# A change to a kernel

A Trainium2 kernel in raw Bass. Each change is traced through the code before it is run; then its result is given, and at the end why.

## The inputs

From the reference program:

~~~python
kernel_name = 'mk_adaln_attn_ffn_d1_seqx_r8_685fd6'
~~~

The reference program's inputs, by name, type and shape:

~~~text
x: float32 [128, 32, 256]
cond_2048: float32 [128, 256]
L0_cond_W_ih: float32 [256, 768]
L0_cond_W_hh: float32 [256, 768]
L0_cond_b_ih: float32 [768]
L0_cond_b_hh: float32 [768]
L0_attn_Wq: float32 [256, 256]
L0_attn_bq: float32 [256]
L0_attn_Wk: float32 [256, 256]
L0_attn_bk: float32 [256]
L0_attn_Wv: float32 [256, 256]
L0_attn_bv: float32 [256]
L0_attn_Wo: float32 [256, 256]
L0_attn_bo: float32 [256]
L0_cond2_coupling: float32 [256, 256]
L0_cond2_bias: float32 [256]
L0_ffn_w_gate: float32 [832, 256]
L0_ffn_w_up: float32 [832, 256]
L0_ffn_w_down: float32 [256, 832]
~~~

## The kernel

This version passes the check below. Parts that the changes do not touch are left out, as marked.

~~~python
import math
from contextlib import ExitStack
import concourse.bass as bass
from concourse import mybir
F32 = mybir.dt.float32
BF16 = mybir.dt.bfloat16
FP16 = mybir.dt.float16
F32R = mybir.dt.float32r
ALU = mybir.AluOpType
ACT = mybir.ActivationFunctionType
X = mybir.AxisListType.X
T = 32
B = 128
NI = 832
NK = 7
DT = 0.01
EPSILON = 0.08
ALPHA = 0.7
BETA = 0.8
CLAMP = 20.0
HALF = 1536.0
MAGIC = 12582912.0 + 0x6600
TINY = 1e-5
def bulk_units():
    first = [("gi", 0, m) for m in range(6)]
    at_step = []
    for t in range(T):
        n, i = divmod(t, 2)
        here = [("gi", n + 1, 3 * i + m) for m in range(3)] if n < 15 else []
        here += [("qk", n - 1, 2 * i + m) for m in range(2)] if n > 0 else []
        at_step.append(here)
    last = [("qk", 15, i) for i in range(4)]
    number = {u: i for i, u in enumerate(first + sum(at_step, []) + last)}
    return first, at_step, last, number
def build(nc, xT, condT, wih, whh, bih, bhh, wq, wk, wv, wo, bqkvo, coupT, cbias, wgT, wuT, wdT, out):
    c = DT / 2
    K1 = EPSILON * c
    A = K1 * BETA
    SH = ALPHA / BETA
    n2 = 1 - A + A * A
    n3 = 1 - 2 * A * n2
    U = 3 / K1
# ... lines 43 to 50 left out
    with ExitStack() as ctx:
        def sb(name, shape, dt=F32):
            return ctx.enter_context(nc.sbuf_tensor(name, shape, dt))
        def sem(name):
            return ctx.enter_context(nc.semaphore(name))
        PS = ctx.enter_context(nc.psum_tensor("PS", [128, 8, 512], F32))
# ... lines 57 to 67 left out
        ba = sb("ba", [128, 4, 2])
# ... lines 69 to 71 left out
        ones = sb("ones", [128, 128])
        wsum = sb("wsum", [128, 4])
        wmean = sb("wmean", [128, 4])
        wscale = sb("wscale", [128, 4])
        mag = sb("mag", [128, 2])
        big = sb("big", [128, 8256])
        kp = lambda d: d.rearrange("(k p) n -> p k n", p=128)
        halves = lambda a: a.rearrange("p (k n) -> p k n", k=2)
        two = lambda a: a.rearrange("p (m n) -> p m n", m=2)
        raw = lambda a: a.bitcast(F32R)
# ... lines 82 to 94 left out
        gi = big[:, 0:3072].rearrange("p (r m n) -> p r m n", r=2, m=6)
        g_r, g_u, g_az, g_z, g_o, g_zh, g_h0, g_h1 = (big[:, 3072 + 256 * i:3328 + 256 * i] for i in range(8))
        g_h = [two(g_h0), two(g_h1)]
        wih_hi, wih_lo = (halves(part[:, 1536 * i:1536 * (i + 1)]) for i in range(2))
        wqk_hi, wqk_lo = (part[:, 3072 + 1024 * i:4096 + 1024 * i].rearrange("p (w k n) -> p w k n", w=2, k=2)
                          for i in range(2))
        x_hi, x_lo = ([halves(part[:, at + 512 * r:at + 512 * (r + 1)]) for r in range(2)] for at in (5120, 6144))
        h_hi, h_lo = ([halves(part[:, at + 512 * r:at + 512 * (r + 1)]) for r in range(2)] for at in (7168, 8192))
        hb = h_s[:, :, :].rearrange("p k (b t) -> p k b t", t=T)
        PR, PN, PZ = PS[:, 0, 0:256], PS[:, 1, 0:256], PS[:, 2, 0:256]
        cut = lambda at, n: halves(part[:, at:at + n])
        v_hi, v_lo = ([cut(at, 1024), cut(at + 2048, 1024)] for at in (0, 1024))
        wv_hi, wv_lo, wo_hi, wo_lo = cut(5120, 512), cut(5632, 512), cut(8192, 512), cut(8704, 512)
        f_hi, f_lo = ([a] * 7 + [b] for a, b in ((cut(6144, 1024), v_hi[0]), (cut(7168, 1024), v_lo[0])))
        Vs = [big[:, 1024 * r:1024 * (r + 1)].rearrange("p (g n) -> p g n", g=4) for r in range(2)]
        PT = [big[:, 2048 + 2048 * r:4096 + 2048 * r].rearrange("p (u n) -> p u n", u=16) for r in range(2)]
        Sc, Sm, Ee, Pn = (big[:, 6144 + 512 * i:6656 + 512 * i].rearrange("p (u n) -> p u n", u=16)
                          for i in range(4))
        mx, sm, ri = (big[:, 8192 + 16 * i:8208 + 16 * i] for i in range(3))
        feats = [PS[:, 5:7, :]] * 7 + [PS[:, 3:5, :]]
        bc = lambda v: v.rearrange("p (u o) -> p u o", o=1).broadcast_to([128, 16, 32])
        quads = [slice(32 * j, 32 * j + 32) for j in range(4)]
        unit = lambda g, hd: (hd % 2) * 8 + g * 2 + hd // 2
        out_bank = lambda i, m: {(5, 1): 2, (6, 1): 0, (7, 0): 1, (7, 1): 2}.get((i, m), 7)
        pos = [0]
        h_all = flat(h_s[:, :, :])
        areas = [h_all[:, 2240:4096], h_all[:, 5888:8192], flat(q_s[:, :, :]), big[:, :]]
        def take(n):
            if pos[0] + n > areas[0].shape[1]:
                areas.pop(0)
                pos[0] = 0
            at = pos[0]
            pos[0] += n
            return areas[0][:, at:at + n]
        coupU = halves(take(512))
        id_q1, id_s2, id_z3 = (take(128) for _ in range(3))
        qn = [take(256) for _ in range(2)]
        pn = [take(256) for _ in range(2)]
        qs = [take(256) for _ in range(3)]
# ... lines 134 to 139 left out
        hf = take(NK * 128)
# ... lines 141 to 162 left out
        ld_whh = [sem(f"ld_whh{i}") for i in range(3)]
        ld_x0 = [sem("ld_x0a"), sem("ld_x0b")]
        ld_x = [None] + [sem(f"ld_x{n}") for n in range(1, 8)]
        ld_b, ld_cond, ld_ba, ld_wqk, ld_wv, ld_cb = (
            sem(n) for n in ("ld_b", "ld_cond", "ld_ba", "ld_wqk", "ld_wv", "ld_cb"))
        ld_wo, ld_coup, ld_wd = sem("ld_wo"), sem("ld_coup"), sem("ld_wd")
        ld_w = [sem("ld_wg"), sem("ld_wu")]
        s_const = sem("s_const")
        s_bg, s_wih, s_wqk, s_x1 = sem("s_bg"), sem("s_wih"), sem("s_wqk"), sem("s_x1")
        s_xhi, s_xlo = sem("s_xhi"), sem("s_xlo")
        s_r, s_n, s_z = sem("s_r"), sem("s_n"), sem("s_z")
        s_ar, s_u, s_v, s_az, s_a, s_h = (sem(n) for n in ("s_ar", "s_u", "s_v", "s_az", "s_a", "s_h"))
        s_sr, s_tn, s_sz, s_so = sem("s_sr"), sem("s_tn"), sem("s_sz"), sem("s_so")
        s_hi, s_hb, s_hlo, s_hlo31 = sem("s_hi"), sem("s_hb"), sem("s_hlo"), sem("s_hlo31")
        s_bulk, s_gi, s_qk, s_qka = sem("s_bulk"), sem("s_gi"), sem("s_qk"), sem("s_qka")
        s_wv, s_vs0, s_wo, s_zero, s_vhi, s_split = (
            sem(n) for n in ("s_wv", "s_vs0", "s_wo", "s_zero", "s_vhi", "s_split"))
        s_S, s_Vp, s_pv, s_o = sem("s_S"), sem("s_Vp"), sem("s_pv"), sem("s_o")
        s_V, s_sc, s_e, s_fhi = sem("s_V"), sem("s_sc"), sem("s_e"), sem("s_fhi")
        s_mx, s_sm, s_sum, s_ri, s_P, s_PT, s_F, s_add = (
            sem(n) for n in ("s_mx", "s_sm", "s_sum", "s_ri", "s_P", "s_PT", "s_F", "s_add"))
        s_wz, s_abs, s_wsum, s_wmean, s_wrec, s_wrnd, s_wtop, s_wq, s_wd = (
            sem(n) for n in ("s_wz", "s_abs", "s_wsum", "s_wmean", "s_wrec", "s_wrnd", "s_wtop", "s_wq", "s_wd"))
        s_q0, s_cb, s_mag, s_cp = sem("s_q0"), sem("s_cb"), sem("s_mag"), sem("s_cp")
        s_x1t, s_x1k, s_dr = sem("s_x1t"), sem("s_x1k"), sem("s_dr")
        s_th, s_sq, s_w, s_ps, s_next, s_seed = (sem(n) for n in ("s_th", "s_sq", "s_w", "s_ps", "s_next", "s_seed"))
        s_t3, s_t4, s_p, s_q = (sem(n) for n in ("s_t3", "s_t4", "s_p", "s_q"))
        s_u3, s_uz, s_v1, s_W3, s_WZ, s_dq, s_t1, s_t2 = (
            sem(n) for n in ("s_u3", "s_uz", "s_v1", "s_W3", "s_WZ", "s_dq", "s_t1", "s_t2"))
        s_turnq, s_turnqi, s_gate, s_up, s_turnh, s_down = (
            sem(n) for n in ("s_turnq", "s_turnqi", "s_gate", "s_up", "s_turnh", "s_down"))
        s_red, s_tq, s_s1, s_hN, s_mxh, s_thh, s_s2, s_osc, s_out, s_wvec = (
# ... lines 195 to 200 left out
        def slot_free(e, u):
            if number[u] >= 5:
                kind, a, b = numbered[number[u] - 5]
                if kind == "gi":
                    e.wait_ge(s_gi, 6 * a + b + 1)
                else:
                    e.wait_ge(s_qk, 4 * a + b + 1)
        bulk_bank = lambda u: PS[:, 3 + number[u] % 5, 0:256]
        def sync(sp):
# ... lines 210 to 224 left out
            sp.dma_start(wcut(whh_s, 1), wcut(kp(whh), 1)).then_inc(ld_whh[1], 16)
            sp.dma_start(ba[:, :, :], bqkvo).then_inc(ld_ba, 16)
            for i, w in enumerate((wq, wk)):
                sp.dma_start(wqk_s[:, i], kp(w)).then_inc(ld_wqk, 16)
# ... lines 229 to 251 left out
        def tensor(pe):
            def bulk_unit(u):
# ... lines 254 to 280 left out
                r.then_inc(s_bulk, 1)
            def keep_warm(bank, n):
                for i in range(n):
                    pe.matmul(PS[:, bank, 0:128], ones[:, :], ones[:, :], start=True, stop=True)
# ... lines 285 to 324 left out
            def scores(i):
                if i:
                    pe.wait_ge(s_sc, i)
                else:
                    pe.wait_ge(s_qk, 61)
                    pe.wait_ge(s_qka, 3)
                for g in range(4):
                    for kk in range(2):
                        for j in range(4):
                            at = (4 * i + g) * 128 + 32 * j
                            for a in (0, 64):
                                r = pe.matmul(PS[quads[j], a // 64, (2 * g + kk) * 32:(2 * g + kk + 1) * 32],
                                              q_s[a:a + 64, kk, at:at + 32], k_s[a:a + 64, kk, at:at + 32],
                                              start=True, stop=True)
                r.then_inc(s_S, 1)
            def values(i, hf):
                hi, lo = v_hi[i % 2], v_lo[i % 2]
                if (i, hf) == (0, 0):
                    pe.wait_ge(s_wv, 2)
                    pe.wait_ge(s_vs0, 1)
                    pe.wait_ge(s_qka, 1)
                elif hf == 0:
                    pe.wait_ge(s_split, i)
                if (i, hf) != (0, 0):
                    pe.wait_ge(s_V, 2 * i + hf)
                for g in (2 * hf, 2 * hf + 1):
                    at = slice(g * 128, (g + 1) * 128)
                    passes = [(hi[:, k, at], w[:, k, :]) for w in (wv_lo, wv_hi) for k in range(2)]
                    passes += [(lo[:, k, at], wv_hi[:, k, :]) for k in range(2)]
                    for n, (x, w) in enumerate(passes):
                        if (i, g, n) == (0, 0, 4):
                            pe.wait_ge(s_vs0, 2)
                        r = pe.matmul(PS[:, 4, (g % 2) * 256:(g % 2) * 256 + 256], raw(x), raw(w), start=n == 0,
                                      stop=n == 5)
                r.then_inc(s_Vp, 1)
            def feats_of(i):
                pe.wait_ge(s_V, 2 * i + 2)
                if i == 7:
                    pe.wait_ge(s_sc, 8)
                elif i:
                    pe.wait_ge(s_F, 2 * i)
                pe.wait_ge(s_PT, i + 1)
                for g in range(4):
                    for hd in range(4):
                        a = 64 * (hd % 2)
                        r = pe.matmul(feats[i][a:a + 64, hd // 2, g * 128:(g + 1) * 128], Vs[i % 2][:, g, hd * 64:(hd + 1) * 64],
                                      PT[i % 2][:, unit(g, hd), :], start=True, stop=True)
                r.then_inc(s_pv, 1)
            def weight_sum(w):
                pe.wait_ge(s_abs, w + 1)
                pe.matmul(PS[:, 7, w:w + 1], ones[:, :], wsum[:, w:w + 1], start=True, stop=True).then_inc(s_wsum, 1)
            def project(i, m):
                bank, ms = out_bank(i, m), slice(m * 128, (m + 1) * 128)
                if (i, m) == (0, 0):
                    pe.wait_ge(s_wo, 2)
                elif m == 0 and i in (3, 4, 5):
                    pe.wait_ge(s_wmean, i - 2)
                elif (i, m) == (6, 0):
                    pe.wait_ge(s_add, 11)
                elif (i, m) == (7, 1):
                    pe.wait_ge(s_add, 12)
                elif bank == 7:
                    pe.wait_ge(s_add, 2 * i + m)
                else:
                    pe.wait_ge(s_sc, 8)
                for k in range(2):
                    pe.wait_ge(s_F, 2 * i + k + 1)
                    passes = [(w[:, k, ms], x[:, k, :]) for w, x in ((wo_lo, f_hi[i]), (wo_hi, f_lo[i]), (wo_hi, f_hi[i]))]
                    for n, (w, x) in enumerate(passes):
                        r = pe.matmul(PS[:, bank, :], raw(w), raw(x), start=k == 0 and n == 0, stop=k == 1 and n == 2)
                r.then_inc(s_o, 1)
            for i in range(10):
                if i == 0:
                    values(0, 0)
                if i < 8:
                    scores(i)
                if 1 <= i < 8:
                    values(i, 0)
                if i == 8:
                    feats_of(7)
                if i >= 2:
                    if i in (5, 6, 7):
                        pe.wait_ge(s_add, 2 * (i - 2))
                        weight_sum(i - 5)
                    project(i - 2, 0)
# ... lines 410 to 413 left out
                if 1 <= i < 8:
                    feats_of(i - 1)
            def add(m, w, x):
                return pe.matmul(PS[:, m, 0:128], w, x, start=False, stop=True, skip_group_check=True)
            def coupled(slot, scale=None, x=None):
                for m in range(2):
                    pe.wait_ge(s_seed, 2 * slot + m + 1)
                    pe.wait_ge(s_th, 2 * slot + 1)
                    add(m, coupU[:, 0, m * 128:(m + 1) * 128], cm(th[slot % 2], 0))
                    pe.wait_ge(s_th, 2 * slot + 2)
                    r = add(m, coupU[:, 1, m * 128:(m + 1) * 128], cm(th[slot % 2], 1))
                    if x is not None:
                        r = add(m, scale, cm(x, m))
                    r.then_inc(s_ps, 1)
            pe.wait_ge(s_add, 13)
            keep_warm(7, 9)
            pe.wait_ge(s_cp, 4)
            for t in range(T):
                if t >= 1:
                    i = t - 1
                    if i:
                        pe.wait_ge(s_qiT, i)
                    for k in range(2):
                        pe.wait_ge(s_q, 2 * i + k + 1)
                        r = pe.transpose(cm(pq, k), cm(qn[t % 2], k), ident[:, :])
                    r.then_inc(s_turnq, 1)
                coupled(4 * t)
                if t == 0:
                    keep_warm(7, 3)
                if t >= 3:
                    i = t - 3
# ... lines 445 to 487 left out
                if t >= 2:
                    i = t - 2
                    if i == 0:
                        pe.wait_ge(s_add, 16)
                    else:
                        pe.wait_ge(s_x1k, i)
# ... lines 494 to 508 left out
            def turn_middle(i):
                pe.wait_ge(s_hqT, i)
                pe.wait_ge(s_hf, i + 1)
                for k in range(NK):
                    r = pe.transpose(ph[:, k * 128:(k + 1) * 128], low(hf[:, k * 128:(k + 1) * 128]), identh[:, :])
                r.then_inc(s_turnh, 1)
            def down(i, to=po):
                pe.wait_ge(s_hqT, i + 1)
                for k in range(NK):
                    r = pe.matmul(to, hqT[:, k, :], wd_q[:, k, :], start=k == 0, stop=k == NK - 1)
                r.then_inc(s_down, 1)
# ... lines 520 to 573 left out
        def scalar(ac):
            def gi_out(u):
                kind, n, m = u
                if n == 0 and m == 0:
                    ac.wait_ge(s_bg, 2)
                ac.wait_ge(s_bulk, number[u] + 1)
                ac.activation(gi[:, n % 2, m, :], bulk_bank(u), ACT.Identity, bias=bg[:, m:m + 1]).then_inc(s_gi, 1)
            ac.wait_ge(s_const, 1)
            ac.activation(wsum[:, 3:4], ones[:, 0:1], ACT.Sigmoid)
            for u in first:
                gi_out(u)
            for t in range(T):
# ... lines 586 to 598 left out
                ac.wait_ge(s_h, t + 1)
                ac.activation(raw(h_hi[t // 2 % 2][:, :, t % 2 * B:(t % 2 + 1) * B]), hn, ACT.Copy).then_inc(s_hi, 1)
            ac.wait_ge(s_const, 1)
            ac.activation(wsum[:, 3:4], ones[:, 0:1], ACT.Exp)
            ac.wait_ge(s_hb, T)
            ac.activation(raw(v_hi[0]), h_s[:, :, 0:512], ACT.Copy).then_inc(s_vs0, 1)
            for u in (last[0], last[2], last[3]):
                kind, j, i = u
                w, m = divmod(i, 2)
                dst = (q_s, k_s)[w][:, m, :].rearrange("p (b t) -> p t b", t=T)[:, 2 * j:2 * j + 2, :]
                ac.wait_ge(s_bulk, number[u] + 1)
                ac.activation(dst, bulk_bank(u).rearrange("p (t b) -> p t b", t=2), ACT.Identity,
                              bias=ba[:, w, m:m + 1]).then_inc(s_qka, 1)
            def keep_values(i, hf):
                if i >= 2 and hf == 0:
                    ac.wait_ge(s_pv, i - 1)
                ac.wait_ge(s_Vp, 2 * i + hf + 1)
                ac.activation(Vs[i % 2][:, 2 * hf:2 * hf + 2, :].rearrange("p g n -> p (g n)"), PS[:, 4, :],
                              ACT.Copy).then_inc(s_V, 1)
            def keep_scores(i):
                if i:
                    ac.wait_ge(s_sm, i)
                ac.wait_ge(s_S, i + 1)
                ac.activation(Sc.rearrange("p (r u) n -> p r (u n)", r=2), PS[:, 0:2, 0:256], ACT.Copy,
                              scale=0.5).then_inc(s_sc, 1)
            def keep_feats(i):
                if 0 < i < 7:
                    ac.wait_ge(s_o, 2 * i)
                ac.wait_ge(s_pv, i + 1)
                for kk in range(2):
                    ac.activation(raw(f_hi[i][:, kk, :]), feats[i][:, kk, :], ACT.Identity,
                                  bias=ba[:, 2, kk:kk + 1]).then_inc(s_fhi, 1)
            def weight_abs(w):
                ac.wait_ge(ld_wd if w == 2 else ld_w[w], 32 if w == 2 else 16)
                if w == 1:
                    ac.wait_ge(s_Vp, 8)
                if w == 2:
                    ac.wait_ge(s_wz, 1)
                    ac.wait_ge(s_Vp, 10)
                ac.activation(w_dst[w], w_src[w], ACT.Abs, accum_out=wsum[:, w:w + 1]).then_inc(s_abs, 1)
            def weight_round(w):
                if w == 0:
                    ac.wait_ge(s_mag, 1)
                ac.wait_ge(s_wrec, w + 1)
                ac.activation(w_src[w], w_src[w], ACT.Identity, scale=wscale[:, w:w + 1],
                              bias=mag[:, 0:1]).then_inc(s_wrnd, 1)
            for i in range(9):
                if i == 8:
                    keep_feats(7)
                if i < 8:
# ... lines 649 to 662 left out
                    if i == 0:
                        ac.wait_ge(ld_wo, 16)
                        ac.activation(raw(wo_hi), wo_s, ACT.Copy).then_inc(s_wo, 1)
                if 1 <= i < 8:
                    keep_feats(i - 1)
            def drive_block(n, k, a=0, b=512):
                ac.activation(drive[:, n % 2, k, a:b], x_s[:, k, n * 512 + a:n * 512 + b], ACT.Identity,
                              bias=cb[:, k:k + 1], scale=U).then_inc(s_dr, 1)
            def integers(i):
                if i == 0:
                    ac.wait_ge(s_mag, 2)
                ac.wait_ge(s_s1, i + 1)
                ac.activation(qf, pq, ACT.Identity, scale=q_at(i, 4), bias=mag[:, 0:1]).then_inc(s_qf, 1)
            def stage(slot):
                s = slot % 4
# ... lines 678 to 686 left out
                if slot == 0:
                    ac.wait_ge(s_F, 16)
                ac.activation(sqP, src, ACT.Square, scale=math.sqrt(cube[s])).then_inc(s_sq, 1)
            for t in range(T):
                stage(4 * t)
                if t == 0:
                    weight_round(2)
                    ac.wait_ge(s_cb, 1)
                    ac.wait_ge(s_add, 16)
                    for k in range(2):
                        drive_block(0, k, 0, 128)
                    for k in range(2):
                        drive_block(0, k, 128, 512)
                if t >= 3:
                    i = t - 3
                    ac.wait_ge(s_s2, i + 1)
                    ac.activation(hf[:, 0:NI], hN[i % 2], ACT.Identity, scale=h_at(i, 4), bias=mag[:, 0:1]).then_inc(s_hf, 1)
                stage(4 * t + 1)
                if t >= 3:
# ... lines 706 to 730 left out
                if t >= 1:
# ... lines 732 to 734 left out
                    ac.activation(by416(sg), pg, ACT.Silu, scale=q_at(i, 2)).then_inc(s_sg, 1)
            def middle(i, a=0, b=NI):
                ac.wait_ge(s_s2, i + 1)
                ac.activation(hf[:, a:b], hN[i % 2][:, a:b], ACT.Identity, scale=h_at(i, 4),
                              bias=mag[:, 0:1]).then_inc(s_hf, 1)
            def middle_turned(i):
                ac.wait_ge(s_down, i)
                ac.wait_ge(s_turnh, i + 1)
                ac.activation(hqT, ph.rearrange("p (k n) -> p k n", k=NK), ACT.Copy, bias=-HALF).then_inc(s_hqT, 1)
# ... lines 744 to 764 left out
        def vector(ve):
# ... lines 766 to 769 left out
            for i in range(3):
                ve.wait_ge(ld_wih[i], 16)
            ve.tensor_copy(raw(wih_hi), wih_s).then_inc(s_wih, 1)
            ve.wait_ge(s_wih, 1)
            ve.tensor_tensor(raw(wih_lo), wih_s, wih_hi, ALU.subtract).then_inc(s_wih, 1)
            ve.wait_ge(ld_x0[1], 32)
            ve.tensor_copy(raw(x_hi[1]), x_s[:, :, 256:512]).then_inc(s_x1, 1)
            ve.wait_ge(s_x1, 1)
            ve.tensor_tensor(raw(x_lo[1]), x_s[:, :, 256:512], x_hi[1], ALU.subtract).then_inc(s_x1, 1)
            def qk_out(u):
                kind, j, i = u
                w, m = divmod(i, 2)
                dst = (q_s, k_s)[w][:, m, :].rearrange("p (b t) -> p t b", t=T)[:, 2 * j:2 * j + 2, :]
                if j == 0 and i == 0:
                    ve.wait_ge(ld_ba, 16)
                ve.wait_ge(s_bulk, number[u] + 1)
                ve.tensor_scalar(dst, bulk_bank(u).rearrange("p (t b) -> p t b", t=2), ba[:, w, m:m + 1], None,
                                 ALU.add).then_inc(s_qk, 1)
            for t in range(T):
# ... lines 789 to 793 left out
                if t == 1:
                    ve.wait_ge(ld_wqk, 32)
                    ve.tensor_copy(raw(wqk_hi), wqk_s).then_inc(s_wqk, 1)
                if t in (2, 3):
                    ve.wait_ge(s_wqk, t - 1)
                    ve.tensor_tensor(raw(wqk_lo[:, t - 2]), wqk_s[:, t - 2], wqk_hi[:, t - 2],
                                     ALU.subtract).then_inc(s_wqk, 1)
                if t == T - 2:
                    ve.wait_ge(ld_wv, 16)
                    ve.wait_ge(s_bulk, number["gi", 15, 5] + 1)
                    ve.tensor_copy(raw(wv_hi), wv_s[:, :, :]).then_inc(s_wv, 1)
                if t == T - 1:
                    ve.wait_ge(s_wv, 1)
                    ve.tensor_tensor(raw(wv_lo), wv_s[:, :, :], wv_hi, ALU.subtract).then_inc(s_wv, 1)
                ve.wait_ge(s_gi, 6 * (n + 1))
                ve.wait_ge(s_r, t + 1)
# ... lines 810 to 822 left out
                ve.wait_ge(s_so, t + 1)
                ve.tensor_tensor(g_u, g_u, g_o, ALU.mult).then_inc(s_a, 1)
                if t >= 2:
                    ve.wait_ge(s_hlo, t - 1)
# ... lines 827 to 831 left out
                else:
                    hi, lo = (a[1][:, :, B:2 * B] for a in (h_hi, h_lo))
                    qk_out(qks[0])
                    ve.wait_ge(s_hi, T)
                    ve.tensor_tensor(raw(lo), hn, hi, ALU.subtract).then_inc(s_hlo31, 1)
                    qk_out(qks[1])
                if n < 14:
                    if col == 0 and n % 2 == 0:
                        ve.wait_ge(ld_x[(n + 2) // 2], 32)
                    at = (n + 2) * 256 + col
                    ve.tensor_copy(raw(x_hi[n % 2][:, :, col:col + B]), x_s[:, :, at:at + B]).then_inc(s_xhi, 1)
            ve.wait_ge(s_vs0, 1)
            ve.tensor_tensor(raw(v_lo[0]), h_s[:, :, 0:512], v_hi[0], ALU.subtract).then_inc(s_vs0, 1)
            qk_out(last[1])
            def maximum(i):
                ve.wait_ge(s_sc, i + 1)
                ve.tensor_reduce(mx, Sc, X, ALU.max).then_inc(s_mx, 1)
                if i:
                    ve.wait_ge(s_e, i)
                ve.wait_ge(s_mx, i + 1)
                ve.tensor_tensor(Sm, Sc, bc(mx), ALU.subtract).then_inc(s_sm, 1)
            def normal(i):
                ve.wait_ge(s_e, i + 1)
                ve.tensor_reduce(sm, Ee, X, ALU.add).then_inc(s_sum, 1)
                ve.wait_ge(s_sum, i + 1)
                ve.reciprocal(ri, sm).then_inc(s_ri, 1)
                ve.wait_ge(s_ri, i + 1)
                ve.tensor_tensor(Pn, Ee, bc(ri), ALU.mult).then_inc(s_P, 1)
            def turn(i):
                if i < 2:
                    ve.wait_ge(s_zero, i + 1)
                else:
                    ve.wait_ge(s_pv, i - 1)
                ve.wait_ge(s_P, i + 1)
                for r in quads:
                    o = ve.transpose(PT[i % 2][r, :, r], Pn[r, :, :])
                o.then_inc(s_PT, 1)
            def keep_feats(i):
                for kk in range(2):
                    ve.wait_ge(s_fhi, 2 * i + kk + 1)
                    ve.scalar_tensor_tensor(raw(f_lo[i][:, kk, :]), feats[i][:, kk, :], ba[:, 2, kk:kk + 1],
                                            f_hi[i][:, kk, :], ALU.add, ALU.subtract).then_inc(s_F, 1)
            def residual(i, m):
                xd = x_s[:, m, :].rearrange("p (t b) -> p t b", b=B)[:, :, 16 * i:16 * i + 16]
                ve.wait_ge(s_o, 2 * i + m + 1)
                ve.scalar_tensor_tensor(xd, PS[:, out_bank(i, m), :].rearrange("p (b t) -> p t b", t=T),
                                        ba[:, 3, m:m + 1], xd, ALU.add, ALU.add).then_inc(s_add, 1)
            def weight_mean(w):
                ve.wait_ge(s_wsum, w + 1)
                ve.tensor_scalar(wmean[:, w:w + 1], PS[:, 7, w:w + 1], 1.0 / (NI * 256), TINY, ALU.mult,
                                 ALU.max).then_inc(s_wmean, 1)
            def weight_scale(w):
                ve.wait_ge(s_wmean, w + 1)
                ve.reciprocal(wscale[:, w:w + 1], wmean[:, w:w + 1]).then_inc(s_wrec, 1)
            def weight_top(w, half):
                n = (NK * 128 if w == 2 else NI)
                at = slice(half * n, (half + 1) * n)
                ve.wait_ge(s_wrnd, w + 1)
                ve.tensor_scalar(w_dst[w][:, at], w_src[w][:, at], MAGIC, 1.0, ALU.subtract, ALU.min).then_inc(s_wtop, 1)
            def weight_quant(w):
                ve.wait_ge(s_wtop, 2 * w + 2)
                ve.tensor_scalar(w_dst[w], w_dst[w], -1.0, None, ALU.max).then_inc(s_wd if w == 2 else s_wq, 1)
            def start_values():
                condf = flat(cond[:, :, :])
                ve.wait_ge(s_split, 7)
                ve.wait_ge(s_S, 8)
                ve.tensor_copy(qn[0], condf)
                ve.tensor_scalar(pn[0], condf, SH, U, ALU.subtract, ALU.mult).then_inc(s_q0, 1)
                ve.wait_ge(ld_cb, 16)
                ve.tensor_scalar(cb[:, :], cb[:, :], SH, U, ALU.subtract, ALU.mult).then_inc(s_cb, 1)
                ve.memset(hf[:, NI:NK * 128], MAGIC).then_inc(s_mag, 1)
                ve.memset(wvec, 1.0 / 127.0).then_inc(s_wvec, 1)
                ve.wait_ge(s_wvec, 1)
                ve.tensor_scalar(wvec[:, 1:3], wmean[:, 0:2], 1.0 / 127.0, None, ALU.mult).then_inc(s_wvec, 1)
                ve.tensor_scalar(wvec[:, 4:5], wmean[:, 2:3], 1.0 / 127.0, None, ALU.mult).then_inc(s_wvec, 1)
            for i in range(8):
                if i >= 5:
# ... lines 909 to 911 left out
                if i == 1:
                    ve.wait_ge(s_wo, 1)
                    ve.tensor_tensor(raw(wo_lo), wo_s, wo_hi, ALU.subtract).then_inc(s_wo, 1)
                if 2 <= i < 7:
                    residual(i - 2, 0)
# ... lines 917 to 933 left out
            def seed_1(t):
                if t:
                    ve.wait_ge(s_p, t)
                else:
                    ve.wait_ge(s_add, 16)
                ve.wait_ge(s_dr, drive_done(t))
                for m in range(2):
                    if t:
                        ve.wait_ge(s_next, 8 * t - 1 + m)
                    ve.tensor_tensor(PS[:, m, 0:128], I_at(t)[:, m], cm(pn[t % 2], m), ALU.subtract).then_inc(s_seed, 1)
            def seed_2(t, m):
                ve.wait_ge(s_next, 8 * t + 1 + m)
                ve.scalar_tensor_tensor(PS[:, m, 0:128], cm(pn[t % 2], m), -(1 - A), I_at(t)[:, m], ALU.mult,
                                        ALU.add).then_inc(s_seed, 1)
            def seed_3(t, m):
                ve.wait_ge(s_W3, t + 1)
                ve.wait_ge(s_next, 8 * t + 3 + m)
                ve.scalar_tensor_tensor(PS[:, m, 0:128], cm(qn[t % 2], m), (1 + 2 * A * kap) / (2 * c4), cm(W3, m),
                                        ALU.mult, ALU.add).then_inc(s_seed, 1)
            def seed_4(t):
                ve.wait_ge(s_dq, t + 1)
                ve.wait_ge(s_WZ, t + 1)
                for m in range(2):
                    ve.wait_ge(s_next, 8 * t + 5 + m)
                    ve.scalar_tensor_tensor(PS[:, m, 0:128], cm(dq, m), 1 / c4, cm(WZ, m), ALU.mult,
                                            ALU.add).then_inc(s_seed, 1)
            def cubic(slot, src):
                s = slot % 4
                ve.wait_ge(s_sq, slot + 1)
                ve.scalar_tensor_tensor(w_, sqP, cube[s] * own[s], src, ALU.subtract, ALU.mult).then_inc(s_w, 1)
            def nexts(slot, dst):
                ve.wait_ge(s_w, slot + 1)
                for m in range(2):
                    ve.wait_ge(s_ps, 2 * slot + m + 1)
                    ve.scalar_tensor_tensor(dst(m), PS[:, m, 0:128], of_ps[slot % 4], cm(w_, m), ALU.mult,
                                            ALU.subtract).then_inc(s_next, 1)
            cubic(0, qn[0])
            residual(7, 0)
# ... lines 972 to 974 left out
            for t in range(T):
                q = qn[t % 2]
                def product(i, g):
                    at = slice(g * 416, (g + 1) * 416)
                    ve.scalar_tensor_tensor(hN[i % 2][:, at], pg[:, g], q_at(i, 3), sg[:, at], ALU.mult,
                                            ALU.mult).then_inc(s_hN, 1)
                seed_1(t)
                if t < 2:
# ... lines 983 to 991 left out
                if t >= 1:
                    i = t - 1
                    ve.wait_ge(s_turnq, i + 1)
                    ve.tensor_reduce(q_at(i, 0), pq, X, ALU.max, apply_absolute_value=True).then_inc(s_red, 1)
                nexts(4 * t, lambda m: cm(qs[0], m))
                seed_2(t, 0)
# ... lines 998 to 1021 left out
                if t >= 2:
                    i = t - 2
                    ve.wait_ge(s_hN, 2 * i + 2)
                    ve.tensor_reduce(h_at(i, 0), hN[i % 2], X, ALU.max, apply_absolute_value=True).then_inc(s_mxh, 1)
                cubic(4 * t + 2, qs[1])
                nexts(4 * t + 2, lambda m: cm(qs[2], m))
                seed_4(t)
                if t >= 2:
                    ve.wait_ge(s_mxh, i + 1)
                    ve.scalar_tensor_tensor(h_at(i, 1, 2), wide(h_at(i, 0), 2), TINY, wvec[:, 3:5], ALU.max,
                                            ALU.mult).then_inc(s_thh, 1)
                if t < T - 1:
                    ve.wait_ge(s_t2, t + 1)
                    ve.wait_ge(s_next, 8 * t + 4)
                    ve.scalar_tensor_tensor(t3, t2, horner[2], qs[1], ALU.mult, ALU.add).then_inc(s_t3, 1)
                cubic(4 * t + 3, qs[2])
                if t < T - 1:
                    ve.wait_ge(s_t3, t + 1)
                    ve.wait_ge(s_next, 8 * t + 6)
                    ve.scalar_tensor_tensor(t4, t3, horner[3], qs[2], ALU.mult, ALU.add).then_inc(s_t4, 1)
                if t >= 2:
                    ve.wait_ge(s_thh, i + 1)
# ... lines 1044 to 1049 left out
            def middle_scale(i):
                ve.wait_ge(s_hN, 2 * i + 2)
                ve.tensor_reduce(h_at(i, 0), hN[i % 2], X, ALU.max, apply_absolute_value=True).then_inc(s_mxh, 1)
                ve.wait_ge(s_mxh, i + 1)
                ve.scalar_tensor_tensor(h_at(i, 1, 2), wide(h_at(i, 0), 2), TINY, wvec[:, 3:5], ALU.max,
                                        ALU.mult).then_inc(s_thh, 1)
                ve.wait_ge(s_thh, i + 1)
                ve.reciprocal(h_at(i, 4), h_at(i, 1)).then_inc(s_s2, 1)
            def put_out(i, down, x1):
                ve.wait_ge(s_down, i + 1)
                ve.wait_ge(s_st[i % 2], 16 * (i // 2))
                ve.scalar_tensor_tensor(ob[i % 2], down, h_at(i, 2), x1, ALU.mult, ALU.add).then_inc(s_outv, 1)
            i = T - 1
            ve.wait_ge(s_turnq, T)
            ve.tensor_reduce(q_at(i, 0), pq, X, ALU.max, apply_absolute_value=True).then_inc(s_red, 1)
            ve.wait_ge(s_red, T)
            ve.scalar_tensor_tensor(q_at(i, 1, 3), wide(q_at(i, 0), 3), TINY, wvec[:, 0:3], ALU.max,
                                    ALU.mult).then_inc(s_tq, 1)
            ve.wait_ge(s_tq, T)
            ve.reciprocal(q_at(i, 4), q_at(i, 1)).then_inc(s_s1, 1)
# ... lines 1070 to 1085 left out
            ve.tensor_scalar(hqT[:, 4:NK], z_ph.rearrange("p (k n) -> p k n", k=3), HALF, None,
                             ALU.subtract).then_inc(s_hqTv, 1)
            ve.wait_ge(s_x1v, 1)
            put_out(T - 3, po, x1z[:, 0])
# ... lines 1090 to 1094 left out
            ve.tensor_scalar(hqT[:, 4:NK], z_ph.rearrange("p (k n) -> p k n", k=3), HALF, None,
                             ALU.subtract).then_inc(s_hqTv, 1)
            put_out(T - 1, z_po, x1z[:, 2])
        def gpsimd(po_):
            po_.memset(ones[:, :], 1.0).then_inc(s_const, 1)
            po_.memset(ident[:, :], 0.0).then_inc(s_const, 1)
            po_.wait_ge(s_const, 2)
# ... lines 1102 to 1105 left out
            for t in range(T):
                n, col = t // 2, t % 2 * B
                hn = g_h[t % 2]
                hi, lo = (a[n % 2][:, :, col:col + B] for a in (h_hi, h_lo))
                po_.wait_ge(s_h, t + 1)
                po_.tensor_copy(hb[:, :, :, t], hn).then_inc(s_hb, 1)
                if t < T - 1:
                    po_.wait_ge(s_hi, t + 1)
                    po_.tensor_tensor(raw(lo), hn, hi, ALU.subtract).then_inc(s_hlo, 1)
                if n < 14:
                    at = (n + 2) * 256 + col
                    po_.wait_ge(s_xhi, t + 1)
                    po_.tensor_tensor(raw(x_lo[n % 2][:, :, col:col + B]), x_s[:, :, at:at + B],
                                      x_hi[n % 2][:, :, col:col + B], ALU.subtract).then_inc(s_xlo, 1)
            po_.wait_ge(s_hlo31, 1)
            po_.wait_ge(s_hlo, T - 1)
            po_.wait_ge(s_hb, T)
            for r in range(2):
                po_.memset(PT[r][:, :, :], 0.0).then_inc(s_zero, 1)
            for i in range(9):
                if i < 7:
                    src, hi, lo = h_s[:, :, (i + 1) * 512:(i + 2) * 512], v_hi[(i + 1) % 2], v_lo[(i + 1) % 2]
                    if i:
                        po_.wait_ge(s_Vp, 2 * i)
                        po_.wait_ge(s_P, i)
                    po_.tensor_copy(raw(hi), src).then_inc(s_vhi, 1)
                    if i == 0:
                        po_.wait_ge(s_bulk, number[last[-1]] + 1)
                    po_.wait_ge(s_vhi, i + 1)
                    po_.tensor_tensor(raw(lo), src, hi, ALU.subtract).then_inc(s_split, 1)
                if i == 8:
                    po_.wait_ge(ld_coup, 16)
                    po_.wait_ge(s_Vp, 16)
                    po_.wait_ge(s_P, 8)
                    po_.tensor_scalar(coupU, coup, U, 0.0, ALU.mult, ALU.add).then_inc(s_cp, 1)
                    for dst, f in ((id_q1, (1 - kap) / c4), (id_s2, -kap / c4), (id_z3, (2 - 2 * kap) / c4)):
                        po_.tensor_scalar(dst, ident[:, :], f, 0.0, ALU.mult, ALU.add).then_inc(s_cp, 1)
            for t in range(T):
                p, q = pn[t % 2], qn[t % 2]
# ... lines 1145 to 1148 left out
                if t < T - 1:
                    po_.tensor_scalar(v1, p, horner[0], 0.0, ALU.mult, ALU.add).then_inc(s_v1, 1)
                if t:
                    po_.wait_ge(s_seed, 8 * t + 2)
                po_.tensor_scalar(uz, p, -n3, 0.0, ALU.mult, ALU.add).then_inc(s_uz, 1)
                po_.tensor_scalar(u3, p, -n2, 0.0, ALU.mult, ALU.add).then_inc(s_u3, 1)
                if t < T - 1:
                    if t:
# ... lines 1157 to 1174 left out
                po_.wait_ge(s_next, 8 * t + 2)
                po_.tensor_tensor(dq, qs[0], q, ALU.subtract).then_inc(s_dq, 1)
                if t < T - 1:
                    po_.wait_ge(s_t4, t + 1)
# ... lines 1179 to 1191 left out
def kernel(x, cond_2048, L0_cond_W_ih, L0_cond_W_hh, L0_cond_b_ih, L0_cond_b_hh, L0_attn_Wq, L0_attn_bq,
# ... lines 1193 to 1198 left out
    def cols(b):
        return np.asarray(b).reshape(-1, 128).T
# ... lines 1201 to 1213 left out
    args = [nc.dram_tensor(k, v.shape, mb.dt.from_np(v.dtype), kind="ExternalInput").ap() for k, v in arrays.items()]
    out = nc.dram_tensor("out", (128, 32, 256), mb.dt.float32, kind="ExternalOutput").ap()
# ... lines 1216 to 1219 left out
~~~

## The check

Each version is built for the chip and then run in the instruction-level simulator with its race detector on. The run must end, and the outputs must be finite and agree with the reference within bounds. A version can fail by a data race, a semaphore race, a deadlock, NaN or inf, wrong values, a read of memory that it has not written, or a refusal by the build. The simulator fills memory that was never written with NaN and refuses most reads of bytes that still belong to an earlier tile.

## Change 1, to the kernel above

~~~diff
--- before.py
+++ after.py
@@ -107,15 +107,17 @@
         wv_hi, wv_lo, wo_hi, wo_lo = cut(5120, 512), cut(5632, 512), cut(8192, 512), cut(8704, 512)
         f_hi, f_lo = ([a] * 7 + [b] for a, b in ((cut(6144, 1024), v_hi[0]), (cut(7168, 1024), v_lo[0])))
         Vs = [big[:, 1024 * r:1024 * (r + 1)].rearrange("p (g n) -> p g n", g=4) for r in range(2)]
-        PT = [big[:, 2048 + 2048 * r:4096 + 2048 * r].rearrange("p (u n) -> p u n", u=16) for r in range(2)]
+        PT = [big[:, 2048 + 512 * r:2560 + 512 * r] for r in range(2)]
         Sc, Sm, Ee, Pn = (big[:, 6144 + 512 * i:6656 + 512 * i].rearrange("p (u n) -> p u n", u=16)
                           for i in range(4))
         mx, sm, ri = (big[:, 8192 + 16 * i:8208 + 16 * i] for i in range(3))
-        feats = [PS[:, 5:7, :]] * 7 + [PS[:, 3:5, :]]
+        fb = lambda a, n: PS[:, a:a + n, :].rearrange("p b (h n) -> p (b h) n", h=2)
+        feats = [PS[:, 4:8, 0:256]] * 7 + [fb(1, 2)]
+        of_g = lambda a: a.rearrange("p (j g t) -> p g j t", j=4, g=4)
         bc = lambda v: v.rearrange("p (u o) -> p u o", o=1).broadcast_to([128, 16, 32])
         quads = [slice(32 * j, 32 * j + 32) for j in range(4)]
         unit = lambda g, hd: (hd % 2) * 8 + g * 2 + hd // 2
-        out_bank = lambda i, m: {(5, 1): 2, (6, 1): 0, (7, 0): 1, (7, 1): 2}.get((i, m), 7)
+        out_bank = lambda i, m: {(5, 1): 0, (6, 1): 5, (7, 0): 6, (7, 1): 7}.get((i, m), 3)
         pos = [0]
         h_all = flat(h_s[:, :, :])
         areas = [h_all[:, 2240:4096], h_all[:, 5888:8192], flat(q_s[:, :, :]), big[:, :]]
@@ -175,8 +177,8 @@
         s_sr, s_tn, s_sz, s_so = sem("s_sr"), sem("s_tn"), sem("s_sz"), sem("s_so")
         s_hi, s_hb, s_hlo, s_hlo31 = sem("s_hi"), sem("s_hb"), sem("s_hlo"), sem("s_hlo31")
         s_bulk, s_gi, s_qk, s_qka = sem("s_bulk"), sem("s_gi"), sem("s_qk"), sem("s_qka")
-        s_wv, s_vs0, s_wo, s_zero, s_vhi, s_split = (
-            sem(n) for n in ("s_wv", "s_vs0", "s_wo", "s_zero", "s_vhi", "s_split"))
+        s_wv, s_vs0, s_wo, s_vhi, s_split = (
+            sem(n) for n in ("s_wv", "s_vs0", "s_wo", "s_vhi", "s_split"))
         s_S, s_Vp, s_pv, s_o = sem("s_S"), sem("s_Vp"), sem("s_pv"), sem("s_o")
         s_V, s_sc, s_e, s_fhi = sem("s_V"), sem("s_sc"), sem("s_e"), sem("s_fhi")
         s_mx, s_sm, s_sum, s_ri, s_P, s_PT, s_F, s_add = (
@@ -342,7 +344,6 @@
                 if (i, hf) == (0, 0):
                     pe.wait_ge(s_wv, 2)
                     pe.wait_ge(s_vs0, 1)
-                    pe.wait_ge(s_qka, 1)
                 elif hf == 0:
                     pe.wait_ge(s_split, i)
                 if (i, hf) != (0, 0):
@@ -354,7 +355,7 @@
                     for n, (x, w) in enumerate(passes):
                         if (i, g, n) == (0, 0, 4):
                             pe.wait_ge(s_vs0, 2)
-                        r = pe.matmul(PS[:, 4, (g % 2) * 256:(g % 2) * 256 + 256], raw(x), raw(w), start=n == 0,
+                        r = pe.matmul(PS[:, 2, (g % 2) * 256:(g % 2) * 256 + 256], raw(x), raw(w), start=n == 0,
                                       stop=n == 5)
                 r.then_inc(s_Vp, 1)
             def feats_of(i):
@@ -364,15 +365,22 @@
                 elif i:
                     pe.wait_ge(s_F, 2 * i)
                 pe.wait_ge(s_PT, i + 1)
-                for g in range(4):
-                    for hd in range(4):
-                        a = 64 * (hd % 2)
-                        r = pe.matmul(feats[i][a:a + 64, hd // 2, g * 128:(g + 1) * 128], Vs[i % 2][:, g, hd * 64:(hd + 1) * 64],
-                                      PT[i % 2][:, unit(g, hd), :], start=True, stop=True)
+                for js in ((0, 2), (1, 3)) if i == 7 else ((0, 1, 2, 3),):
+                    if js == (1, 3):
+                        pe.matmul(feats[7][:, 1, 0:128], ones[:, :], ones[:, :], start=True, stop=True)
+                    for g in range(4):
+                        for kk in range(2):
+                            for j in js:
+                                for a in (0, 64):
+                                    hd = 2 * kk + a // 64
+                                    r = pe.matmul(feats[i][a:a + 64, j, (4 * kk + g) * T:(4 * kk + g + 1) * T],
+                                                  Vs[i % 2][quads[j], g, hd * 64:(hd + 1) * 64],
+                                                  PT[i % 2][quads[j], unit(g, hd) * T:(unit(g, hd) + 1) * T],
+                                                  start=True, stop=True)
                 r.then_inc(s_pv, 1)
             def weight_sum(w):
                 pe.wait_ge(s_abs, w + 1)
-                pe.matmul(PS[:, 7, w:w + 1], ones[:, :], wsum[:, w:w + 1], start=True, stop=True).then_inc(s_wsum, 1)
+                pe.matmul(PS[:, 3, w:w + 1], ones[:, :], wsum[:, w:w + 1], start=True, stop=True).then_inc(s_wsum, 1)
             def project(i, m):
                 bank, ms = out_bank(i, m), slice(m * 128, (m + 1) * 128)
                 if (i, m) == (0, 0):
@@ -381,15 +389,15 @@
                     pe.wait_ge(s_wmean, i - 2)
                 elif (i, m) == (6, 0):
                     pe.wait_ge(s_add, 11)
-                elif (i, m) == (7, 1):
-                    pe.wait_ge(s_add, 12)
-                elif bank == 7:
+                elif (i, m) == (6, 1):
+                    pe.wait_ge(s_F, 14)
+                elif bank == 3:
                     pe.wait_ge(s_add, 2 * i + m)
-                else:
+                elif i == 5:
                     pe.wait_ge(s_sc, 8)
                 for k in range(2):
                     pe.wait_ge(s_F, 2 * i + k + 1)
-                    passes = [(w[:, k, ms], x[:, k, :]) for w, x in ((wo_lo, f_hi[i]), (wo_hi, f_lo[i]), (wo_hi, f_hi[i]))]
+                    passes = [(w[:, k, ms], of_g(x[:, k, :])) for w, x in ((wo_lo, f_hi[i]), (wo_hi, f_lo[i]), (wo_hi, f_hi[i]))]
                     for n, (w, x) in enumerate(passes):
                         r = pe.matmul(PS[:, bank, :], raw(w), raw(x), start=k == 0 and n == 0, stop=k == 1 and n == 2)
                 r.then_inc(s_o, 1)
@@ -426,7 +434,7 @@
                         r = add(m, scale, cm(x, m))
                     r.then_inc(s_ps, 1)
             pe.wait_ge(s_add, 13)
-            keep_warm(7, 9)
+            keep_warm(3, 9)
             pe.wait_ge(s_cp, 4)
             for t in range(T):
                 if t >= 1:
@@ -613,7 +621,7 @@
                 if i >= 2 and hf == 0:
                     ac.wait_ge(s_pv, i - 1)
                 ac.wait_ge(s_Vp, 2 * i + hf + 1)
-                ac.activation(Vs[i % 2][:, 2 * hf:2 * hf + 2, :].rearrange("p g n -> p (g n)"), PS[:, 4, :],
+                ac.activation(Vs[i % 2][:, 2 * hf:2 * hf + 2, :].rearrange("p g n -> p (g n)"), PS[:, 2, :],
                               ACT.Copy).then_inc(s_V, 1)
             def keep_scores(i):
                 if i:
@@ -626,7 +634,8 @@
                     ac.wait_ge(s_o, 2 * i)
                 ac.wait_ge(s_pv, i + 1)
                 for kk in range(2):
-                    ac.activation(raw(f_hi[i][:, kk, :]), feats[i][:, kk, :], ACT.Identity,
+                    ac.activation(raw(f_hi[i][:, kk, :]).rearrange("p (j n) -> p j n", j=4),
+                                  feats[i][:, :, kk * 128:(kk + 1) * 128], ACT.Identity,
                                   bias=ba[:, 2, kk:kk + 1]).then_inc(s_fhi, 1)
             def weight_abs(w):
                 ac.wait_ge(ld_wd if w == 2 else ld_w[w], 32 if w == 2 else 16)
@@ -858,19 +867,17 @@
                 ve.wait_ge(s_ri, i + 1)
                 ve.tensor_tensor(Pn, Ee, bc(ri), ALU.mult).then_inc(s_P, 1)
             def turn(i):
-                if i < 2:
-                    ve.wait_ge(s_zero, i + 1)
-                else:
+                if i >= 2:
                     ve.wait_ge(s_pv, i - 1)
                 ve.wait_ge(s_P, i + 1)
-                for r in quads:
-                    o = ve.transpose(PT[i % 2][r, :, r], Pn[r, :, :])
-                o.then_inc(s_PT, 1)
+                ve.transpose(PT[i % 2], Pn.rearrange("p u n -> p (u n)")).then_inc(s_PT, 1)
             def keep_feats(i):
+                by_j = lambda a: a.rearrange("p (j n) -> p j n", j=4)
+                ve.wait_ge(s_fhi, 2 * i + 2)
                 for kk in range(2):
-                    ve.wait_ge(s_fhi, 2 * i + kk + 1)
-                    ve.scalar_tensor_tensor(raw(f_lo[i][:, kk, :]), feats[i][:, kk, :], ba[:, 2, kk:kk + 1],
-                                            f_hi[i][:, kk, :], ALU.add, ALU.subtract).then_inc(s_F, 1)
+                    ve.scalar_tensor_tensor(by_j(raw(f_lo[i][:, kk, :])), feats[i][:, :, kk * 128:(kk + 1) * 128],
+                                            ba[:, 2, kk:kk + 1], by_j(f_hi[i][:, kk, :]), ALU.add,
+                                            ALU.subtract).then_inc(s_F, 1)
             def residual(i, m):
                 xd = x_s[:, m, :].rearrange("p (t b) -> p t b", b=B)[:, :, 16 * i:16 * i + 16]
                 ve.wait_ge(s_o, 2 * i + m + 1)
@@ -878,7 +885,7 @@
                                         ba[:, 3, m:m + 1], xd, ALU.add, ALU.add).then_inc(s_add, 1)
             def weight_mean(w):
                 ve.wait_ge(s_wsum, w + 1)
-                ve.tensor_scalar(wmean[:, w:w + 1], PS[:, 7, w:w + 1], 1.0 / (NI * 256), TINY, ALU.mult,
+                ve.tensor_scalar(wmean[:, w:w + 1], PS[:, 3, w:w + 1], 1.0 / (NI * 256), TINY, ALU.mult,
                                  ALU.max).then_inc(s_wmean, 1)
             def weight_scale(w):
                 ve.wait_ge(s_wmean, w + 1)
@@ -1120,8 +1127,6 @@
             po_.wait_ge(s_hlo31, 1)
             po_.wait_ge(s_hlo, T - 1)
             po_.wait_ge(s_hb, T)
-            for r in range(2):
-                po_.memset(PT[r][:, :, :], 0.0).then_inc(s_zero, 1)
             for i in range(9):
                 if i < 7:
                     src, hi, lo = h_s[:, :, (i + 1) * 512:(i + 2) * 512], v_hi[(i + 1) % 2], v_lo[(i + 1) % 2]
~~~

### Trace

1. Hunks in order.
 - Layouts: `PT` becomes two flat [128,512] slices, big columns 2048:2560 and 2560:3072. `feats` moves to banks 4-7 (256 columns each), and for i=7 to banks 1-2 as four half banks. `of_g` is new, and `out_bank` becomes 3, with 0, 5, 6, 7 late.
 - `s_zero` is dropped.
 - `values` loses the `s_qka` wait and moves from bank 4 to bank 2.
 - `feats_of` uses K=32 matmuls, and a full matmul separates two halves when i=7.
 - `weight_sum`, `weight_mean` and one `keep_warm` move from bank 7 to bank 3; the waits in `project` change and its moving operand becomes `of_g(...)`.
 - Scalar `keep_values` reads bank 2; scalar `keep_feats` reads [128,4,128].
 - Vector `turn` becomes one transpose; vector `keep_feats` waits for both `s_fhi` first.
 - The gpsimd memsets of PT go.

2. PT and the transpose. Scores put query t of batch j at partition 32j+t, unit `(hd%2)*8+g*2+hd//2`, key along n. The Trainium skill describes the Vector transpose as independent 32x32 blocks, not a 128x128 transpose. One [128,512] transpose therefore gives PT[32j+key, 32u+query], with no cross-quadrant movement. The old zeros served a K=128 product over a block-diagonal matrix; with K=32 per j none are read, so losing the memset loses no data. All 512 columns are written each time.

3. First overwrite of PT. Columns 2048:3072 lay in `gi` slot r=1 (1536:3072). `turn(0)` waits `s_P` 1, which follows `s_e`, `s_sm`, `s_sc`, `s_S`, and `scores(0)` waits `s_qk` 61, needing h of step 31. That h consumed the last gi, so every gi reader is done. For i=2, `s_pv` 1 means feats(0) read PT[0]; for i=7, `s_pv` 6 means feats(5) read PT[1]. Closed.

4. Does removing the memsets let gpsimd run too early? It still waits `s_hlo31`, `s_hlo` 31 and `s_hb` 32 before `tensor_copy(raw(hi), src)`. v_hi[1] is part 2048:3072, over `wih_lo`; the gi products ended before h31. v_lo[1], over wqk, still waits for the last bulk number. Closed.

5. Dropped `s_qka` wait. Units number 6+90+60+4=160; last[0] is 156, bank 3+156%5=4. That wait protected bank 4. Bank 2 instead held `PZ`. `values(0,0)` waits `s_vs0` 1, which scalar raises after `s_hb` 32, after `s_h` 32, which needed z of step 31. PZ is therefore read. Later trips wait `s_V` 2i+hf, the scalar evacuation of the same bank: (0,1) needs 1, (3,0) needs 6, (7,1) needs 15. Closed.

6. Banks 4-7 for feats(0). `scores(0)` earlier on the same queue waits `s_qk` 61 and `s_qka` 3, all 64 qk units, so every bulk bank is read; gi reads ended earlier. For i=1..6, `s_F` 2i says Vector read both halves, and Vector itself waited for both scalar reads by `s_fhi`. Bank 3 for project (0,0) is covered by the same scores wait.

7. Row tiles in one bank. The Trainium skill warns that two different row tiles writing one bank at once collide. For i<7, row tile j writes only bank 4+j, so each bank sees one row tile; a=0 and a=64 are column tiles, which may share a bank. For i=7, j=0 and 1 both use bank 1, and 2 and 3 bank 2. The loop issues j in (0,2), bank 1 and bank 2, then a 128-row matmul, then (1,3). The full matmul occupies all rows, so j=1 and j=3 cannot run beside j=0 and j=2. Its output, half 1 columns 0:128, is exactly kk=0, g=0..3 of j=1, rewritten afterward with start=True. All products are single-pass, so cleared bits lose nothing.

8. feats(7) entry. `s_sc` 8 means bank 1's scores are read; `s_V` 16 means bank 2's values are read. The view `(b h)` merges evenly at a step of 256 elements. No out-of-range index: 4 halves, columns up to 256.

9. Index algebra. Bank j, column (4kk+g)*32+t holds head 2kk+a/64 in rows a:a+64. Lhs is Vs[32j.., g, hd*64..], K=32 keys; rhs is PT[32j.., unit*32..], N=32. `keep_feats` stores f[:,kk, j*128+g*32+t]. `of_g` reads g, j, t, so position is (4g+j)*32+t, the batch order that scores' `(4*i+g)*128+32*j` defines and residual's `(b t)` expects. Values agree. Free order is 4x4x32 against 512 output columns: equal counts, three free dimensions, innermost 32 contiguous. The builder's shape check is not printed.

10. Vector and scalar on the same banks. Each kk now spans all four feats banks, so scalar reading kk=1 while Vector reads kk=0 would collide. `ve.wait_ge(s_fhi, 2 * i + 2)` puts both scalar reads first. Vector takes one PSUM input; f_hi and ba are SBUF. The float32r destinations are still written through `raw`. Closed.

11. project waits. Bank 3: (0,1) waits `s_add` 1, (2,0) waits 4, (3,0) waits `s_wmean` 1 after `s_add` 6 before weight_sum, (6,0) waits 11, covering (5,0). (5,1) in bank 0 waits `s_sc` 8. (6,1) in bank 5 waits `s_F` 14: feats(6) read by both engines. (7,0) and (7,1), banks 6 and 7, have no entry branch, but `s_F` 15 precedes any matmul. No new wait points forward: `s_F` 14 is already needed by `project(6, 0)`.

12. keep_warm. `keep_warm(3, 9)` follows `s_add` 13, residual (6,0), the last bank 3 reader. Question: does the unchanged `keep_warm(7, 3)` overwrite (7,1) in bank 7? It follows `coupled(0)`, which waits `s_seed` 2; `seed_1(0)` waits `s_add` 16, so residual (7,1) is read. Closed. The same wait protects banks 0 and 1.

13. `sqP` is written after `s_F` 16, alongside projects in 5, 6, 7 and warm-up in 3. Its definition is left out, so its bank is not established. In the old map, banks 3 and 4 were exactly what that wait released; the new map leaves bank 4 unused after feats(6). A placement in bank 3 would collide, one in bank 4 would not.

14. Weighing. No printed line yields a fault. The riskiest new access is the two row tiles sharing banks 1 and 2 in feats(7), closed by the full `pe.matmul(feats[7][:, 1, 0:128], ...)`; next is the shared-bank read, closed by the `s_fhi` wait. The unseen bank of `sqP` and the four-dimensional moving operand remain as lesser risks. The forecast is a pass.

Verdict before the run: it passes the check (chance of passing: 79 in 100).

### Result

The version failed with a data race.

~~~text
PsumBankConflict: PSUM bank conflict (core 0): PE WRITE(PS) and the earlier PE WRITE(PS) both use PSUM bank 1, partitions 0-31, and nothing orders them: the earlier instruction is PE instruction #2595 and engine PE is only synchronized with PE instructions through #2496. PSUM collision: two Tensor Engine matmuls from different row tiles (stationary operands at SBUF partitions 0 and 32, tiling mode 32x64) write the same PSUM bank quadrant (partitions 0-63 and 0-63) without ordering. The PE array runs different row tiles of one tiling mode concurrently; on trn2 this is NRT error 1004 (PSUM_COLLISION) at 4 or more fp32 columns per matmul and silently wrong sums at 1-2 columns.
Prior Instruction I-3105 :  PE Matmult out=[dt.float32@PS_set+736:[[4096, 64], [1, 32]]] in=[dt.float32@big_set+2784:[[8256, 32], [1, 32]], dt.float32@big_set+1920:[[8256, 32], [1, 64]]] start_tensor_calc=True stop_tensor_calc=True tile_size=(32, 64) tile_position=(0, 0) 
Current Instruction I-3110 :  PE Matmult out=[dt.float32@PS_set+768:[[4096, 64], [1, 32]]] in=[dt.float32@big_set+266752:[[8256, 32], [1, 32]], dt.float32@big_set+265216:[[8256, 32], [1, 64]]] start_tensor_calc=True stop_tensor_calc=True tile_size=(32, 64) tile_position=(32, 0) 
~~~

## Trying a fix

The message names two writes of `feats_of(7)`. Bank 1 starts at 512, so the prior PS_set+736 is columns 224:256: j=0, kk=1, g=3, tile position (32, 64) mode at (0, 0). The current PS_set+768 is the second half's first block: j=1, at (32, 0). Both write partitions 0-63. The new `fb(1, 2)` pairs j=0 with 1 and j=2 with 3 in one bank. The full matmul between the passes, which trace step 7 took as a fence, waits on nothing; PE is synchronized only through #2496. With the shared banks and these row tiles kept, the repair must make the (1, 3) pass wait for completion of the (0, 2) pass. A semaphore on that pass's last matmul covers both banks, since matmuls complete in program order. For i below 7 each j has its own bank.

~~~diff
--- before.py
+++ after.py
@@ -178,6 +178,6 @@
         s_hi, s_hb, s_hlo, s_hlo31 = sem("s_hi"), sem("s_hb"), sem("s_hlo"), sem("s_hlo31")
         s_bulk, s_gi, s_qk, s_qka = sem("s_bulk"), sem("s_gi"), sem("s_qk"), sem("s_qka")
-        s_wv, s_vs0, s_wo, s_vhi, s_split = (
-            sem(n) for n in ("s_wv", "s_vs0", "s_wo", "s_vhi", "s_split"))
+        s_wv, s_vs0, s_wo, s_half, s_vhi, s_split = (
+            sem(n) for n in ("s_wv", "s_vs0", "s_wo", "s_half", "s_vhi", "s_split"))
         s_S, s_Vp, s_pv, s_o = sem("s_S"), sem("s_Vp"), sem("s_pv"), sem("s_o")
         s_V, s_sc, s_e, s_fhi = sem("s_V"), sem("s_sc"), sem("s_e"), sem("s_fhi")
@@ -368,5 +368,5 @@
                 for js in ((0, 2), (1, 3)) if i == 7 else ((0, 1, 2, 3),):
                     if js == (1, 3):
-                        pe.matmul(feats[7][:, 1, 0:128], ones[:, :], ones[:, :], start=True, stop=True)
+                        pe.wait_ge(s_half, 1)
                     for g in range(4):
                         for kk in range(2):
@@ -378,4 +378,6 @@
                                                   PT[i % 2][quads[j], unit(g, hd) * T:(unit(g, hd) + 1) * T],
                                                   start=True, stop=True)
+                    if js == (0, 2):
+                        r.then_inc(s_half, 1)
                 r.then_inc(s_pv, 1)
             def weight_sum(w):
~~~

`s_half` rises once, on the last (0, 2) matmul, and the (1, 3) pass waits for 1, so both shared banks are ordered without a cycle. The removed matmul's output was wholly overwritten, so no value depends on it. The semaphore total equals that before `s_zero` was dropped. `s_pv` still rises once a call. What remains is a later fault hidden by this one, chiefly the left-out bank of `sqP` against bank 3's work. A pass is likely. Chance of passing: 86 in 100.

The patched version passed the check.

The run confirms that ordering the (1, 3) pass after the (0, 2) pass clears the conflict and that the discarded matmul's output was not needed; the patched version was not run on a chip. The patch makes the order that the message found missing. Giving each j its own bank would need two more free banks. "tile position (32, 64) mode at (0, 0)" should read tile size (32, 64), tile position (0, 0).

## Why change 1 failed

The rule comes from the message and from the Trainium skill's PSUM page: different row tiles must not write one bank and quadrant at the same time, and software must order them. Before the change, `feats_of` used all 128 partitions of `Vs` as the stationary operand, so its matmuls differed only in column tile and could share a bank.

By the skill's measurements, unsynchronized writes from different row tiles of one tiling mode to one bank and quadrant harm a chip. Whether the 128-row filler would have separated them there is not settled and was not run.

The trace in hindsight. Step 7 went wrong: "The full matmul occupies all rows, so j=1 and j=3 cannot run beside j=0 and j=2." It found the shared bank and the right hazard, then assumed that occupying the array orders the two passes. Nothing it cited says so. Inside `feats_of(7)` the only increment was the final `r.then_inc(s_pv, 1)`. Step 14 repeated the false closing, though it did name this as the riskiest access.

The recounts hold: 160 units, bank 4 for unit 156, and the column index. Step 13 raised the unseen bank of `sqP` as a possible collision; the patched version leaves that bank map alone, and no conflict was reported there.

To carry over. When matmuls from different row tiles of one tiling mode are moved into one PSUM bank and quadrant, look for a completion increment and a wait, or an explicit drain, between them; a full-array matmul in between is not accepted as ordering by this checker.
